# A change to a kernel

A Trainium2 kernel in raw Bass. Each change is traced through the code before it is run; then its result is given, and at the end why.

## The inputs

From the reference program:

~~~python
kernel_name = 'mk_seq_postln_d1_jaxref_r8_668b85'
~~~

The reference program's inputs, by name, type and shape:

~~~text
L0_attn_x: float32 [1, 2048, 128]
L0_attn_q_proj_weight: float32 [128, 128]
L0_attn_k_proj_weight: float32 [128, 128]
L0_attn_v_proj_weight: float32 [128, 128]
L0_attn_o_proj_weight: float32 [128, 128]
L0_ffn_ln1_w: float32 [128]
L0_ffn_ln1_b: float32 [128]
L0_ffn_w_qkv: float32 [128, 384]
L0_ffn_w_proj: float32 [128, 128]
L0_ffn_ln2_w: float32 [128]
L0_ffn_ln2_b: float32 [128]
L0_ffn_gate_w: float32 [128, 8]
L0_ffn_gate_b: float32 [8]
L0_ffn_w1: float32 [8, 128, 512]
L0_ffn_w2: float32 [8, 512, 128]
~~~

## The kernel

This version passes the check below.

~~~python
from contextlib import ExitStack
import numpy as np
import concourse.bass as bass
from concourse import mybir
ALU = mybir.AluOpType
ACT = mybir.ActivationFunctionType
AX = mybir.AxisListType
F32 = mybir.dt.float32
BF16 = mybir.dt.bfloat16
U32 = mybir.dt.uint32
I32 = mybir.dt.int32
S = 2048
D = 128
H = 16
DK = D // H
E = 8
HID = 4 * D
EPS = 1e-5
THETA = 10000.0
P = 128
NP = 3
ROWS = NP * NP * DK
SHIFT_ROW = 96
KR = SHIFT_ROW + 1
BLK = 512
NB = S // BLK
TB = BLK // P
G = 4
HG = H // G
SCALE = float(1.0 / np.sqrt(DK))
VW = DK + 1
NSUB = 64
RING = 4
UNDER = 64.0 / SCALE
SPAN = 124.0 / SCALE
def steps_of(causal, qb):
    return TB * (qb + 1) if causal else S // P
def first_step(causal, qb):
    return sum(G * steps_of(causal, b) for b in range(qb))
def build(nc, xT_d, x_d, wa_d, wo_d, wqkv_d, wproj_d, ln1w_d, ln1b_d, ln2w_d, ln2b_d, gw_d, gb_d,
          w1_d, w2_d, cos_d, sin_d, ident_d, blk_d, esel_d, cmask_d, iota_d, out_d):
    ctx = ExitStack()
    with ctx:
        def sb(name, shape, dt=F32):
            return ctx.enter_context(nc.sbuf_tensor(name, shape, dt))
        def sem(name):
            return ctx.enter_context(nc.semaphore(name))
        KA = sb("keys_rows", [P, H * S], BF16)
        QA = sb("query_rows", [P, 2 * H * BLK], BF16)
        q3 = sb("q_parts", [P, NP, S], BF16)
        k3 = sb("k_parts", [P, 2, NP, BLK], BF16)
        V = sb("values", [P, (S // P) * H * VW])
        vring = sb("values_ring", [P, RING, HG, 32])
        Pr = sb("probs", [P, 2, HG, BLK])
        xn = sb("x_rows", [P, S // P, D])
        xT = sb("x_cols", [P, S])
        wa = sb("w_attn1", [P, 5 * D])
        wo = sb("w_out1", [P, D])
        wqkv = sb("w_attn2", [P, 3 * D])
        wproj = sb("w_out2", [P, D])
        cos = sb("cos", [P, S])
        sin = sb("sin", [P, S])
        qa = sb("q_work", [P, BLK])
        qb_ = sb("q_work2", [P, BLK])
        ka = sb("k_work", [P, BLK])
        kb_ = sb("k_work2", [P, BLK])
        sq = sb("squares", [P, 3, BLK], BF16)
        accs, attT = qb_, kb_
        zb = sb("z_rows", [P, TB, D])
        att = sb("attn_rows", [P, TB, D])
        ident = sb("ident", [P, P])
        blkf = sb("blk_f", [P, H])
        blk = sb("blk", [P, H], BF16)
        cmask = sb("cmask", [P, P])
        masked = sb("masked", [P, P])
        ln = sb("ln_wb", [P, 4])
        gw = sb("gate_w", [P, E])
        gb = sb("gate_b", [P, E])
        iota = sb("iota", [P, E])
        kblk = sb("k_blockdiag", [P, H * NSUB], BF16)
        rec = sb("recip", [P, TB, HG])
        mnat = sb("row_max", [P, TB, H])
        mpart = sb("row_max_parts", [P, 2])
        lnat = sb("row_low", [P, S // P, H])
        nq2 = sb("q_norms", [H, S], BF16)
        kmx = sb("k_norm_max", [H, 4])
        oks = sb("row_ok", [H, 4])
        negc = sb("neg_shift", [H, S], BF16)
        negf = sb("neg_shift_final", [H, BLK], BF16)
        ones16 = sb("ones16", [H, 1])
        flags = sb("flags", [1, 2 * NB], I32)
        st = sb("ln_stats", [P, TB, 6])
        mv = sb("ln_meanvar", [P, TB, 2])
        nw = sb("ln_newton", [P, 4, TB])
        kaf, qaf = KA[:, :].bitcast(F32), QA[:, :].bitcast(F32)
        w1s = kaf[:, 0:E * HID].rearrange("p (e n) -> p e n", e=E)
        w2s = kaf[:, E * HID:2 * E * HID].rearrange("p (e c d) -> p e c d", e=E, c=TB)
        xe = kaf[:, 2 * E * HID:3 * E * HID].rearrange("p (e t) -> p e t", e=E)
        ms = KA[:, 6 * E * HID:7 * E * HID].rearrange("p (e t) -> p e t", e=E)
        hid = qaf[:, 0:TB * BLK].rearrange("p (c t) -> p c t", c=TB)
        he = qaf[:, TB * BLK:2 * TB * BLK].rearrange("p (c t) -> p c t", c=TB)
        lT, uT, cT = (Pr[0:H, 1, n, :] for n in (1, 2, 3))
        yb = Pr[:, 0, 0, :].rearrange("p (i d) -> p i d", i=TB)
        hT = Pr[:, 0, 1, :]
        yT = Pr[:, 0, 2, :]
        ob = Pr[:, 0, 3, :].rearrange("p (i d) -> p i d", i=TB)
        lg = Pr[:, 1, 0, 0:TB * E].rearrange("p (i e) -> p i e", i=TB)
        mx8 = Pr[:, 1, 0, 64:64 + TB * 8].rearrange("p (i e) -> p i e", i=TB)
        ix8 = Pr[:, 1, 0, 128:128 + TB * 8].bitcast(U32).rearrange("p (i e) -> p i e", i=TB)
        ixf = Pr[:, 1, 0, 192:192 + TB]
        oh = Pr[:, 1, 0, 256:256 + TB * E].rearrange("p (i e) -> p i e", i=TB)
        ohT = Pr[0:E, 1, 1, :].bitcast(BF16)[:, 0:BLK]
        eself = qaf[0:E, 6144:6144 + E * P]
        esel = QA[0:E, 14336:14336 + E * P]
        k_scratch = nc.dram_tensor("k_scratch", (2, NB, NP, DK, H, BLK), BF16, kind="Internal").ap()
        q_scratch = nc.dram_tensor("q_scratch", (2, NB, NP, DK, H, BLK), BF16, kind="Internal").ap()
        ps = ctx.enter_context(nc.psum_tensor("ps", [P, 8, BLK], F32))
        psS = ps[:, 0:4, :]
        acc = ps[:, 4, :]
        psT = ps[:, 5, :]
        ld_a, ld_w, ld_x, ld_m, ld_e = (sem(n) for n in ("ld_a", "ld_w", "ld_x", "ld_m", "ld_e"))
        ld_b = [sem(f"ld_b{b}") for b in range(NB)]
        init, scratch_out = sem("init"), sem("scratch_out")
        dch, pch = sem("dve_chain"), sem("pool_chain")
        A = {}
        for a in (1, 2):
            s = {}
            for n in ("q_proj", "k_proj", "v_proj", "q_taken", "k_taken", "v_taken", "k_mid", "q_split",
                      "k_split", "sq_q", "sq_k", "norm_mm", "norm_taken", "kmx", "root", "ok", "ok_mm", "flag",
                      "low_mm", "low_taken", "lowT", "final",
                      "S", "exp", "pv", "v", "dg", "dg_seen", "evac", "recip", "pt", "norm", "post_t", "post_e", "post_p", "post_x"):
                s[n] = sem(f"a{a}_{n}")
            for n in ("k_rows", "q_rows", "c_row", "gen_s", "gen_f"):
                s[n] = [sem(f"a{a}_{n}{b}") for b in range(NB)]
            A[a] = s
        A[2]["hT"], A[2]["zT"] = sem("a2_hT"), sem("a2_zT")
        m_z, m_zT, m_h, m_g, m_oh, m_ohT, m_ohTs = (sem(f"m_{n}") for n in ("z", "zT", "h", "g", "oh", "ohT", "ohTs"))
        m_mk, m_ms, m_xe, m_pre, m_hid, m_he, m_hd, m_yT, m_yn, m_out, m_done = (
            sem(f"m_{n}") for n in ("mk", "ms", "xe", "pre", "hid", "he", "hd", "yT", "yn", "out", "done"))
        KAv = KA[:, :].rearrange("p (h t) -> p h t", h=H)
        QAv = QA[:, :].rearrange("p (s h t) -> p s h t", s=2, h=H)
        Vv = V[:, :].rearrange("p (k h w) -> p k h w", h=H, w=VW)
        block = ctx.enter_context(nc.Block())
        @block.sync
        def _(sp):
            sp.dma_start(wa[:, :], wa_d).then_inc(ld_a, 16)
            for b in range(NB):
                c = slice(b * BLK, (b + 1) * BLK)
                sp.dma_start(xT[:, c], xT_d[:, c]).then_inc(ld_b[b], 16)
                sp.dma_start(cos[:, c], cos_d[:, c]).then_inc(ld_b[b], 16)
                sp.dma_start(sin[:, c], sin_d[:, c]).then_inc(ld_b[b], 16)
            for t, s in ((blkf, blk_d), (cmask, cmask_d), (ident, ident_d), (wo, wo_d), (wqkv, wqkv_d),
                         (wproj, wproj_d), (gw, gw_d), (iota, iota_d), (gb, gb_d)):
                sp.dma_start(t[:, :], s).then_inc(ld_w, 16)
            for n, s in enumerate((ln1w_d, ln1b_d, ln2w_d, ln2b_d)):
                sp.dma_start(ln[:, n:n + 1], s).then_inc(ld_w, 16)
            sp.dma_start(xn[:, :, :], x_d.rearrange("(t p) d -> p t d", p=P)).then_inc(ld_x, 16)
            parts_out = [0]
            def out_and_in(parts, scratch):
                sp.dma_start(scratch.rearrange("j d h t -> (d h) j t"), parts).then_inc(scratch_out, 16)
                parts_out[0] += 16
                sp.wait_ge(scratch_out, parts_out[0])
                return scratch.rearrange("j d h t -> (j d) h t")
            def key_rows(a, b):
                sp.wait_ge(A[a]["k_split"], b + 1)
                src = out_and_in(k3[:, b % 2], k_scratch[a - 1, b])
                for i in range(NP):
                    for j in range(NP):
                        r = (i * NP + j) * DK
                        sp.dma_start(KAv[r:r + DK, :, b * BLK:(b + 1) * BLK], src[i * DK:(i + 1) * DK]
                                     ).then_inc(A[a]["k_rows"][b], 16)
            def query_rows(a, b):
                sp.wait_ge(A[a]["q_split"], b + 1)
                src = out_and_in(q3[:, :, b * BLK:(b + 1) * BLK], q_scratch[a - 1, b])
                for i in range(NP):
                    r = i * NP * DK
                    sp.dma_start(QAv[r:r + NP * DK, b % 2, :, :], src).then_inc(A[a]["q_rows"][b], 16)
            def shift_row(a, b):
                sp.wait_ge(A[a]["final"], b + 1)
                sp.dma_start(QAv[SHIFT_ROW:SHIFT_ROW + 1, b % 2, :, :], negf[:, :]).then_inc(A[a]["c_row"][b], 16)
            for a in (1, 2):
                causal = a == 1
                if a == 1:
                    sp.wait_ge(init, 3)
                else:
                    sp.wait_ge(A[1]["S"], 2 * first_step(True, NB))
                for b in range(NB):
                    key_rows(a, b)
                    if b < 2:
                        query_rows(a, b)
                shift_row(a, 0)
                for b in range(1, NB):
                    if b >= 2:
                        sp.wait_ge(A[a]["S"], 2 * first_step(causal, b - 1))
                        query_rows(a, b)
                    shift_row(a, b)
            sp.wait_ge(A[2]["S"], 2 * first_step(False, NB))
            sp.dma_start(w1s, w1_d.rearrange("e p n -> p e n")).then_inc(ld_m, 16)
            sp.dma_start(w2s, w2_d.rearrange("e (c p) d -> p e c d", p=P)).then_inc(ld_m, 16)
            sp.dma_start(eself, esel_d).then_inc(ld_e, 16)
            for b in range(NB):
                sp.wait_ge(m_out, b + 1)
                sp.dma_start(out_d[b * BLK:(b + 1) * BLK, :].rearrange("(i p) d -> p i d", p=P), ob
                             ).then_inc(m_done, 16)
                sp.wait_ge(m_done, 16 * (b + 1))
        @block.tensor
        def _(pe):
            def mm(out, l, r, start=True, stop=True):
                return nc.tensor.matmul(out, l, r, start=start, stop=stop, skip_group_check=True)
            def project(a, b):
                s = A[a]
                if a == 1:
                    pe.wait_ge(ld_b[b], 48)
                    src, w = xT[:, b * BLK:(b + 1) * BLK], wa
                    cols = ((0, 0, "q_proj"), (1, 1, "q_proj"), (2, 2, "k_proj"), (3, 3, "k_proj"))
                    vcol = 4
                else:
                    pe.wait_ge(s["hT"], b + 1)
                    src, w = hT, wqkv
                    cols = ((0, 0, "q_proj"), (1, 2, "k_proj"))
                    vcol = 2
                for n, bank, done in cols:
                    pe.wait_ge(s["q_taken" if done[0] == "q" else "k_taken"], b)
                    mm(ps[:, bank, :], w[:, n * D:(n + 1) * D], src).then_inc(s[done], 1)
                pe.wait_ge(s["v_taken"], b)
                for i in range(TB):
                    last = mm(ps[:, 4, i * D:(i + 1) * D], src[:, i * P:(i + 1) * P], w[:, vcol * D:(vcol + 1) * D])
                last.then_inc(s["v_proj"], 1)
            def norms(a, b):
                s = A[a]
                if a == 1 and b == 0:
                    pe.wait_ge(init, 3)
                pe.wait_ge(s["sq_q"], b + 1)
                pe.wait_ge(s["sq_k"], b + 1)
                pe.wait_ge(s["norm_taken"], b)
                mm(ps[0:H, 5, :], blk[:, :], sq[:, 0, :])
                last = mm(ps[0:H, 6, :], blk[:, :], sq[:, 1, :])
                if a == 1:
                    last = mm(ps[0:H, 7, :], blk[:, :], sq[:, 2, :])
                last.then_inc(s["norm_mm"], 1)
            def lows(b):
                s = A[2]
                for i in range(TB):
                    t = b * TB + i
                    if t == 0:
                        pe.wait_ge(s["low_taken"], 1)
                    pe.wait_ge(s["low_taken"], t + 1)
                    for c in range(H * NSUB // BLK):
                        last = mm(ps[:, c, :], q3[:, 0, t * P:(t + 1) * P], kblk[:, c * BLK:(c + 1) * BLK])
                    last.then_inc(s["low_mm"], 1)
                pe.wait_ge(s["low_taken"], (b + 1) * TB + 1)
                pe.wait_ge(s["lowT"], 2 * b)
                for i in range(TB):
                    last = nc.tensor.transpose(ps[0:H, 7, i * P:(i + 1) * P], lnat[:, b * TB + i, :], ident[:, :])
                last.then_inc(s["lowT"], 1)
            def count_ok(a, b):
                pe.wait_ge(A[a]["ok"], b + 1)
                mm(ps[0:1, 5, 0:1], oks[:, 2:3], ones16[:, :]).then_inc(A[a]["ok_mm"], 1)
            def general(a, qb, base):
                s = A[a]
                pe.wait_ge(s["flag"], qb + 1)
                bad = pe.value_load(flags[0:1, (a - 1) * NB + qb:(a - 1) * NB + qb + 1], min_val=0, max_val=H)
                with pe.If(bad != 0):
                    for b in range(qb + 1 if a == 1 else NB):
                        pe.wait_ge(s["k_rows"][b], 16 * NP * NP)
                    pe.wait_ge(s["q_rows"][qb], 16 * NP)
                    pe.wait_ge(s["exp"], 2 * base + 2)
                    with pe.Fori(0, H) as h:
                        for i in range(TB):
                            nk = qb * BLK + (i + 1) * P if a == 1 else S
                            pe.wait_ge(s["gen_f"][qb], h * TB + i + 1)
                            for c in range(0, nk, BLK):
                                n = min(BLK, nk - c)
                                last = mm(ps[:, c // BLK, 0:n],
                                          QA[0:ROWS, bass.ds(h * BLK + (qb % 2) * H * BLK + i * P, P)],
                                          KA[0:ROWS, bass.ds(h * S + c, n)])
                            last.then_inc(s["gen_s"][qb], 1)
                    pe.wait_ge(s["gen_f"][qb], H * TB + 1)
                    for i in range(TB):
                        last = nc.tensor.transpose(ps[0:H, 7, i * P:(i + 1) * P], mnat[:, i, :], ident[:, :])
                    last.then_inc(s["gen_s"][qb], 1)
            def scores(s, slot, g, kt_at, i, t, lo):
                for p in range(2):
                    pe.wait_ge(s["exp"], 2 * t + p + 1)
                    for hh in range(2):
                        h = g * HG + 2 * p + hh
                        last = mm(ps[:, 2 * p + hh, lo:BLK], KA[0:KR, bass.ds(h * S + kt_at, P)],
                                  QA[0:KR, bass.ds(h * BLK + slot * H * BLK + lo, BLK - lo)])
                    last.then_inc(s["S"], 1)
            def values(a, i, t, lo, start, stop, n, cut=None):
                s = A[a]
                pe.wait_ge(s["v"], t + 1)
                pe.wait_ge(s["exp"], 2 * t + 4)
                if cut is not None:
                    pe.wait_ge(s["dg"], cut)
                if start:
                    pe.wait_ge(s["evac"], n)
                for hh in range(HG):
                    last = mm(acc[32 * hh:32 * hh + 32, lo:BLK], vring[:, i, hh, :], Pr[:, i % 2, hh, lo:BLK],
                              start=start, stop=stop)
                last.then_inc(s["pv"], 1)
            def turn(a, n):
                s = A[a]
                pe.wait_ge(s["evac"], n + 1)
                for i in range(TB):
                    last = nc.tensor.transpose(psT[:, i * P:(i + 1) * P], accs[:, i * P:(i + 1) * P], ident[:, :])
                last.then_inc(s["pt"], 1)
            def post_turn(a, qb):
                s = A[a]
                pe.wait_ge(s["norm"], G * (qb + 1))
                pe.wait_ge(s["post_e"], qb)
                for i in range(TB):
                    last = nc.tensor.transpose(ps[:, 6, i * P:(i + 1) * P], att[:, i, :], ident[:, :])
                last.then_inc(s["post_t"], 1)
            def post_project(a, qb):
                s = A[a]
                pe.wait_ge(s["post_e"], qb + 1)
                pe.wait_ge(s["post_x"], qb)
                for i in range(TB):
                    last = mm(ps[:, 7, i * D:(i + 1) * D], attT[:, i * P:(i + 1) * P], (wo if a == 1 else wproj)[:, :])
                last.then_inc(s["post_p"], 1)
            def group(a, qb, g, n, unrolled):
                s = A[a]
                causal = a == 1
                T = steps_of(causal, qb)
                base = first_step(causal, qb)
                t0 = base + g * T
                full = qb if causal else NB
                first = unrolled
                def block_steps(kb, diag, opening):
                    for i in range(TB):
                        lo = i * P if diag else 0
                        t = t0 + kb * TB + i
                        scores(s, qb % 2, g, kb * BLK + i * P, i, t, lo)
                        if opening and i == 0:
                            if not first:
                                values(a, TB - 1, t - 1, (TB - 1) * P if causal else 0, False, True, n,
                                       n * TB if causal else None)
                        else:
                            j = (i - 1) % TB
                            cut = diag and i > 0
                            values(a, j, t - 1, j * P if cut else 0, opening and i == 1, False, n,
                                   n * TB + i if cut else None)
                        if opening and i == 2:
                            if not first:
                                turn(a, n - 1)
                            elif qb > 0:
                                turn(a, n - 1)
                        if first and qb > 0:
                            if (kb, i) == (1, 0):
                                post_turn(a, qb - 1)
                            if (kb, i) == (1, 2):
                                post_project(a, qb - 1)
                block_steps(0, full == 0, True)
                if full > 1:
                    if unrolled:
                        for kb in range(1, full):
                            block_steps(kb, False, False)
                    else:
                        with pe.Fori(1, full) as kb:
                            block_steps(kb, False, False)
                if causal and full > 0:
                    block_steps(full, True, False)
            def attention(a):
                causal = a == 1
                s = A[a]
                general(a, 0, 0)
                for qb in range(NB):
                    base = first_step(causal, qb)
                    T = steps_of(causal, qb)
                    if causal:
                        pe.wait_ge(s["k_rows"][qb], 16 * NP * NP)
                    elif qb == 0:
                        for b in range(NB):
                            pe.wait_ge(s["k_rows"][b], 16 * NP * NP)
                    pe.wait_ge(s["q_rows"][qb], 16 * NP)
                    pe.wait_ge(s["c_row"][qb], 16)
                    group(a, qb, 0, G * qb, True)
                    if qb + 1 < NB:
                        general(a, qb + 1, base + T)
                    with pe.Fori(1, G) as g:
                        group(a, qb, g, G * qb + g, False)
                    values(a, TB - 1, base + G * T - 1, (TB - 1) * P if causal else 0, False, True, 0,
                           G * (qb + 1) * TB if causal else None)
                turn(a, G * NB - 1)
                post_turn(a, NB - 1)
                post_project(a, NB - 1)
            pe.wait_ge(ld_a, 16)
            for b in range(NB):
                project(1, b)
                norms(1, b)
                count_ok(1, b)
            attention(1)
            for b in range(NB):
                pe.wait_ge(A[2]["zT"], 2 * b + 1)
                for i in range(TB):
                    last = nc.tensor.transpose(psT[:, i * P:(i + 1) * P], zb[:, i, :], ident[:, :])
                last.then_inc(A[2]["zT"], 1)
                project(2, b)
                norms(2, b)
            for b in range(NB):
                lows(b)
                count_ok(2, b)
            attention(2)
            pe.wait_ge(ld_m, 32)
            for b in range(NB):
                pe.wait_ge(m_z, b + 1)
                for i in range(TB):
                    last = nc.tensor.transpose(psT[:, i * P:(i + 1) * P], zb[:, i, :], ident[:, :])
                last.then_inc(m_zT, 1)
                pe.wait_ge(m_h, b + 1)
                for i in range(TB):
                    last = mm(ps[:, 6, i * E:(i + 1) * E], hT[:, i * P:(i + 1) * P], gw[:, :])
                last.then_inc(m_g, 1)
                pe.wait_ge(m_oh, b + 1)
                for i in range(TB):
                    last = nc.tensor.transpose(ps[0:E, 7, i * P:(i + 1) * P], oh[:, i, :], ident[:, :])
                last.then_inc(m_ohT, 1)
                pe.wait_ge(m_ohTs, b + 1)
                for e in range(E):
                    pe.wait_ge(m_ms, b * E + max(0, e - 1))
                    mm(ps[:, 5 + e % 2, :], esel[:, e * P:(e + 1) * P], ohT).then_inc(m_mk, 1)
                for c in range(TB):
                    pe.wait_ge(m_hid, b * TB)
                    for e in range(E):
                        if c == 0:
                            pe.wait_ge(m_xe, b * E + e + 1)
                        last = mm(ps[:, c, :], w1s[:, e, c * P:(c + 1) * P], xe[:, e, :], e == 0, e == E - 1)
                    last.then_inc(m_pre, 1)
                for c in range(TB):
                    for e in range(E):
                        n = b * TB * E + c * E + e
                        pe.wait_ge(m_he, n + 1)
                        mm(ps[:, 4, :], w2s[:, e, c, :], he[:, n % TB, :], c == 0 and e == 0,
                           c == TB - 1 and e == E - 1).then_inc(m_hd, 1)
                pe.wait_ge(m_yT, b + 1)
                for i in range(TB):
                    last = nc.tensor.transpose(ps[:, 7, i * P:(i + 1) * P], yT[:, i * P:(i + 1) * P], ident[:, :])
                last.then_inc(m_yn, 1)
        @block.scalar
        def _(act):
            def taken(a, b):
                s = A[a]
                if a == 2:
                    act.wait_ge(s["k_proj"], b + 1)
                    act.wait_ge(s["k_mid"], b)
                    nc.scalar.activation(ka[:, :], ps[:, 2, :], ACT.Copy).then_inc(s["k_taken"], 1)
                act.wait_ge(s["v_proj"], b + 1)
                nc.scalar.activation(Vv[:, b * TB:(b + 1) * TB, :, 0:DK],
                                     ps[:, 4, :].rearrange("p (i h d) -> p i h d", i=TB, h=H),
                                     ACT.Copy).then_inc(s["v_taken"], 1)
            def root(a, b):
                act.wait_ge(A[a]["kmx"], b + 1)
                nc.scalar.activation(uT[:, :], nq2[:, b * BLK:(b + 1) * BLK], ACT.Sqrt,
                                     scale=kmx[:, 2:3]).then_inc(A[a]["root"], 1)
            def exps(a, qb, g, kb, diag):
                s = A[a]
                causal = a == 1
                t0 = first_step(causal, qb) + g * steps_of(causal, qb) + kb * TB
                for i in range(TB):
                    lo = i * P if diag else 0
                    t = t0 + i
                    act.wait_ge(s["pv"], t + 3)
                    for p in range(2):
                        act.wait_ge(s["S"], 2 * t + p + 1)
                        nc.scalar.activation(Pr[:, i % 2, 2 * p:2 * p + 2, lo:BLK], ps[:, 2 * p:2 * p + 2, lo:BLK],
                                             ACT.Exp, scale=SCALE).then_inc(s["exp"], 1)
            def attention(a):
                causal = a == 1
                for qb in range(NB):
                    full = qb if causal else NB
                    with act.Fori(0, G) as g:
                        if full:
                            with act.Fori(0, full) as kb:
                                exps(a, qb, g, kb, False)
                        if causal:
                            exps(a, qb, g, full, True)
            act.wait_ge(init, 3)
            for b in range(NB):
                taken(1, b)
                root(1, b)
            attention(1)
            for b in range(NB):
                taken(2, b)
            for b in range(NB):
                root(2, b)
            attention(2)
            for b in range(NB):
                for e in range(E):
                    act.wait_ge(m_mk, b * E + e + 1)
                    act.wait_ge(m_hd, b * TB * E)
                    nc.scalar.activation(ms[:, e, :], ps[:, 5 + e % 2, :], ACT.Copy).then_inc(m_ms, 1)
                for c in range(TB):
                    act.wait_ge(m_pre, b * TB + c + 1)
                    nc.scalar.activation(hid[:, c, :], ps[:, c, :], ACT.Gelu_apprx_tanh).then_inc(m_hid, 1)
        @block.gpsimd
        def _(pool):
            chain = [0]
            def link(ins):
                chain[0] += 1
                ins.then_inc(pch, 1)
                pool.wait_ge(pch, chain[0])
            def split_k(a, b):
                s = A[a]
                pool.wait_ge(s["k_taken"], b + 1)
                if b >= 2:
                    pool.wait_ge(s["k_rows"][b - 2], 16 * NP * NP)
                elif a == 2:
                    pool.wait_ge(A[1]["k_rows"][b + 2], 16 * NP * NP)
                if a == 1:
                    link(nc.gpsimd.tensor_tensor(ka[:, :], ka[:, :], kb_[:, :], ALU.add))
                kk = k3[:, b % 2]
                link(nc.gpsimd.tensor_copy(kk[:, 0, :], ka[:, :]))
                if b:
                    pool.wait_ge(s["norm_mm"], b)
                elif a == 2:
                    pool.wait_ge(A[1]["norm_mm"], NB)
                nc.gpsimd.tensor_tensor(sq[:, 1, :], ka[:, :], ka[:, :], ALU.mult).then_inc(s["sq_k"], 1)
                pool.wait_ge(s["sq_k"], b + 1)
                link(nc.gpsimd.tensor_tensor(ka[:, :], ka[:, :], kk[:, 0, :], ALU.subtract))
                link(nc.gpsimd.tensor_copy(kk[:, 1, :], ka[:, :]))
                nc.gpsimd.tensor_tensor(kk[:, 2, :], ka[:, :], kk[:, 1, :], ALU.subtract).then_inc(s["k_split"], 1)
                pool.wait_ge(s["k_split"], b + 1)
                pool.sem_inc(s["k_mid"], 1)
            def ring(a, qb, g, kb, diag):
                s = A[a]
                causal = a == 1
                t0 = first_step(causal, qb) + g * steps_of(causal, qb) + kb * TB
                for i in range(TB):
                    t = t0 + i
                    pool.wait_ge(s["pv"], t + 1)
                    nc.gpsimd.tensor_copy(
                        vring[:, i, :, 0:VW],
                        V[:, bass.ds((kb * TB + i) * H * VW + g * HG * VW, HG * VW)].rearrange("p (h w) -> p h w", h=HG)
                    ).then_inc(s["v"], 1)
                    if causal and diag:
                        pool.wait_ge(s["exp"], 2 * t + 4)
                        pool.sem_inc(s["dg_seen"], 1)
                        cut = Pr[:, i % 2, :, i * P:(i + 1) * P]
                        nc.gpsimd.affine_select(out=cut, in_=cut, compare_op=ALU.is_ge, fill=0.0, base=0,
                                                pattern=[[0, HG], [1, P]], channel_multiplier=-1).then_inc(s["dg"], 1)
            link(nc.gpsimd.memset(V[:, :], 1.0))
            link(nc.gpsimd.memset(vring[:, :, :, :], 0.0))
            nc.gpsimd.memset(qaf[64:P, :], 0.0).then_inc(init, 1)
            for a in (1, 2):
                pool.sem_inc(A[a]["pv"], RING)
                pool.sem_inc(A[a]["exp"], 2)
            for a in (1, 2):
                for b in range(NB):
                    split_k(a, b)
                causal = a == 1
                for b in range(NB):
                    pool.wait_ge(A[a]["v_taken"], b + 1)
                for qb in range(NB):
                    full = qb if causal else NB
                    with pool.Fori(0, G) as g:
                        if full:
                            with pool.Fori(0, full) as kb:
                                ring(a, qb, g, kb, False)
                        if causal:
                            ring(a, qb, g, full, True)
            for b in range(NB):
                for e in range(E):
                    pool.wait_ge(m_ms, b * E + e + 1)
                    if e == 0:
                        pool.wait_ge(m_h, b + 1)
                        pool.wait_ge(m_pre, b * TB)
                    nc.gpsimd.tensor_tensor(xe[:, e, :], hT, ms[:, e, :], ALU.mult).then_inc(m_xe, 1)
        @block.vector
        def _(dve):
            chain = [0]
            def link(ins):
                chain[0] += 1
                ins.then_inc(dch, 1)
                dve.wait_ge(dch, chain[0])
            tt, ts = nc.vector.tensor_tensor, nc.vector.tensor_scalar
            def layernorm(dst, src):
                for i in range(TB):
                    ins = nc.vector.bn_stats(st[:, i, :], src[:, i, :])
                link(ins)
                for i in range(TB):
                    ins = nc.vector.bn_aggr(mv[:, i, :], st[:, i, :])
                link(ins)
                v, y, h, t = (nw[:, n, :] for n in range(4))
                link(ts(v, mv[:, :, 1], EPS, None, ALU.add))
                link(ts(y.bitcast(I32), v.bitcast(I32), -0.5, 1597463007.0, ALU.mult, ALU.add))
                link(ts(h, v, -0.5, None, ALU.mult))
                for _ in range(4):
                    link(tt(t, y, y, ALU.mult))
                    link(tt(t, t, h, ALU.mult))
                    link(nc.vector.scalar_tensor_tensor(out=y, in0=t, scalar=1.5, in1=y, op0=ALU.add, op1=ALU.mult))
                for i in range(TB):
                    ins = ts(dst[:, i, :], src[:, i, :], mv[:, i, 0:1], nw[:, 1, i:i + 1], ALU.subtract, ALU.mult)
                return ins
            def split_q(a, b):
                s = A[a]
                c = slice(b * BLK, (b + 1) * BLK)
                if a == 1:
                    dve.wait_ge(ld_b[b], 48)
                    dve.wait_ge(s["q_proj"], 2 * b + 2)
                    tt(qa[:, :], ps[:, 0, :], cos[:, c], ALU.mult)
                    tt(qb_[:, :], ps[:, 1, :], sin[:, c], ALU.mult).then_inc(s["q_taken"], 1)
                    dve.wait_ge(s["k_proj"], 2 * b + 2)
                    dve.wait_ge(s["k_mid"], b)
                    tt(ka[:, :], ps[:, 2, :], cos[:, c], ALU.mult)
                    tt(kb_[:, :], ps[:, 3, :], sin[:, c], ALU.mult).then_inc(s["k_taken"], 1)
                    dve.wait_ge(s["q_taken"], b + 1)
                    link(tt(qa[:, :], qa[:, :], qb_[:, :], ALU.add))
                else:
                    dve.wait_ge(s["q_proj"], b + 1)
                    nc.vector.tensor_copy(qa[:, :], ps[:, 0, :]).then_inc(s["q_taken"], 1)
                    dve.wait_ge(s["q_taken"], b + 1)
                link(nc.vector.tensor_copy(q3[:, 0, c], qa[:, :]))
                if b:
                    dve.wait_ge(s["norm_mm"], b)
                elif a == 2:
                    dve.wait_ge(A[1]["norm_mm"], NB)
                link(tt(sq[:, 0, :], qa[:, :], qa[:, :], ALU.mult))
                link(tt(qa[:, :], qa[:, :], q3[:, 0, c], ALU.subtract))
                link(nc.vector.tensor_copy(q3[:, 1, c], qa[:, :]))
                tt(q3[:, 2, c], qa[:, :], q3[:, 1, c], ALU.subtract).then_inc(s["q_split"], 1)
                dve.wait_ge(s["k_split"], b + 1)
                if a == 1:
                    tt(sq[:, 2, :], q3[:, 0, c], k3[:, b % 2, 0, :], ALU.mult).then_inc(s["sq_q"], 1)
                else:
                    if b == 0:
                        tt(kblk[:, :].rearrange("p (h t) -> p h t", h=H),
                           k3[:, 0, 0, 0:NSUB].unsqueeze(1).to_broadcast([P, H, NSUB]),
                           blk[:, :].unsqueeze(2).to_broadcast([P, H, NSUB]), ALU.mult).then_inc(s["low_taken"], 1)
                    nc.vector.tensor_copy(oks[:, 3:4], ones16[:, :]).then_inc(s["sq_q"], 1)
            def take_norms(a, b):
                s = A[a]
                c = slice(b * BLK, (b + 1) * BLK)
                dve.wait_ge(s["norm_mm"], b + 1)
                if b:
                    dve.wait_ge(s["root"], b) if a == 1 else None
                nc.vector.tensor_copy(nq2[:, c], ps[0:H, 5, :])
                link(nc.vector.tensor_reduce(kmx[:, 1 if b else 0:2 if b else 1], ps[0:H, 6, :], AX.X, ALU.max))
                if b:
                    link(tt(kmx[:, 0:1], kmx[:, 0:1], kmx[:, 1:2], ALU.max))
                if a == 1:
                    link(nc.vector.tensor_copy(lT[:, :], ps[0:H, 7, :]))
                ins = ts(kmx[:, 2:3], kmx[:, 0:1], 1.03, 1e-20, ALU.mult, ALU.add)
                ins.then_inc(s["norm_taken"], 1)
                dve.wait_ge(s["norm_taken"], b + 1)
            def shift(a, b):
                s = A[a]
                c = slice(b * BLK, (b + 1) * BLK)
                dve.sem_inc(s["kmx"], 1)
                dve.wait_ge(s["root"], b + 1)
                link(nc.vector.scalar_tensor_tensor(out=cT[:, :], in0=uT[:, :], scalar=-UNDER, in1=lT[:, :],
                                                    op0=ALU.add, op1=ALU.max))
                link(ts(negc[:, c], cT[:, :], -1.0, None, ALU.mult))
                link(tt(uT[:, :], uT[:, :], lT[:, :], ALU.subtract))
                link(nc.vector.scalar_tensor_tensor(out=cT[:, :], in0=nq2[:, c], scalar=1e-10, in1=uT[:, :],
                                                    op0=ALU.mult, op1=ALU.max))
                link(ts(kmx[:, 3:4], kmx[:, 0:1], 1e-10, None, ALU.mult))
                link(ts(cT[:, :], cT[:, :], kmx[:, 3:4], SPAN, ALU.max, ALU.is_le))
                link(nc.vector.tensor_reduce(oks[:, 0:1], cT[:, :], AX.X, ALU.min))
                ts(oks[:, 2:3], oks[:, 0:1], -1.0, 1.0, ALU.mult, ALU.add).then_inc(s["ok"], 1)
                dve.wait_ge(s["ok_mm"], b + 1)
                nc.vector.tensor_copy(flags[0:1, (a - 1) * NB + b:(a - 1) * NB + b + 1], ps[0:1, 5, 0:1]
                                      ).then_inc(s["flag"], 1)
            def lows(b):
                s = A[2]
                for i in range(TB):
                    t = b * TB + i
                    dve.wait_ge(s["low_mm"], t + 1)
                    nc.vector.tensor_reduce(lnat[:, t, :],
                                            ps[:, 0:2, :].rearrange("p b (h t) -> p (b h) t", t=NSUB),
                                            AX.X, ALU.max).then_inc(s["low_taken"], 1)
                dve.wait_ge(s["lowT"], 2 * b + 1)
                nc.vector.tensor_copy(lT[:, :], ps[0:H, 7, :]).then_inc(s["lowT"], 1)
                dve.wait_ge(s["lowT"], 2 * b + 2)
            def general(a, qb):
                s = A[a]
                dve.wait_ge(s["flag"], qb + 1)
                if qb:
                    dve.wait_ge(s["c_row"][qb - 1], 16)
                bad = dve.value_load(flags[0:1, (a - 1) * NB + qb:(a - 1) * NB + qb + 1], min_val=0, max_val=H)
                with dve.If(bad != 0):
                    dve.sem_inc(s["gen_f"][qb], 1)
                    with dve.Fori(0, H) as h:
                        for i in range(TB):
                            dve.wait_ge(s["gen_s"][qb], h * TB + i + 1)
                            to = mnat[:, i, bass.ds(h, 1)]
                            if a == 1:
                                at = i * P
                                nc.vector.tensor_tensor(masked[:, :], ps[:, qb, at:at + P], cmask[:, :], ALU.add)
                                flat = ps[:, :, :].rearrange("p b t -> p (b t)")
                                n = qb * BLK + at
                                if n:
                                    nc.vector.tensor_reduce(mpart[:, 0:1], flat[:, 0:n], AX.X, ALU.max)
                                else:
                                    nc.vector.memset(mpart[:, 0:1], -3e38)
                                nc.vector.engine_nop()
                                nc.vector.tensor_reduce(mpart[:, 1:2], masked[:, :], AX.X, ALU.max)
                                nc.vector.drain()
                                tt(to, mpart[:, 0:1], mpart[:, 1:2], ALU.max).then_inc(s["gen_f"][qb], 1)
                            else:
                                nc.vector.tensor_reduce(to, ps[:, 0:4, :], AX.XY, ALU.max).then_inc(s["gen_f"][qb], 1)
                    dve.wait_ge(s["gen_s"][qb], H * TB + 1)
                    ts(negc[:, qb * BLK:(qb + 1) * BLK], ps[0:H, 7, :], -1.0, None, ALU.mult)
                    nc.vector.drain()
                nc.vector.tensor_copy(negf[:, :], negc[:, qb * BLK:(qb + 1) * BLK]).then_inc(s["final"], 1)
            def evac(a, n, done):
                s = A[a]
                dve.wait_ge(s["pv"], RING + done)
                nc.vector.tensor_copy(accs[:, :], acc).then_inc(s["evac"], 1)
            def norm(a, n, g):
                s = A[a]
                dve.wait_ge(s["pt"], n + 1)
                v = psT.rearrange("p (i h c) -> p i h c", i=TB, h=HG)
                nc.vector.reciprocal(rec[:, :, :], v[:, :, :, DK]).then_inc(s["recip"], 1)
                dve.wait_ge(s["recip"], n + 1)
                o = att[:, :, bass.ds(g * HG * DK, HG * DK)].rearrange("p i (h d) -> p i h d", h=HG)
                tt(o, v[:, :, :, 0:DK], rec[:, :, :].unsqueeze(3).to_broadcast([P, TB, HG, DK]), ALU.mult
                   ).then_inc(s["norm"], 1)
            def post(a, qb):
                s = A[a]
                dve.wait_ge(s["post_t"], qb + 1)
                nc.vector.tensor_copy(attT[:, :], ps[:, 6, :]).then_inc(s["post_e"], 1)
                dve.wait_ge(s["post_p"], qb + 1)
                xb = xn[:, qb * TB:(qb + 1) * TB, :]
                if a == 1:
                    dve.wait_ge(ld_x, 16)
                    dve.wait_ge(ld_w, 16 * 13)
                    tt(xb, xb, ps[:, 7, :].rearrange("p (i d) -> p i d", i=TB), ALU.add).then_inc(s["post_x"], 1)
                    dve.wait_ge(s["post_x"], qb + 1)
                    link(layernorm(xb, xb))
                else:
                    tt(ys[:, qb * TB:(qb + 1) * TB, :], xb, ps[:, 7, :].rearrange("p (i d) -> p i d", i=TB),
                       ALU.add).then_inc(s["post_x"], 1)
                    dve.wait_ge(s["post_x"], qb + 1)
            def attention(a):
                causal = a == 1
                general(a, 0)
                for qb in range(NB):
                    base, T = first_step(causal, qb), steps_of(causal, qb)
                    if qb:
                        norm(a, G * qb - 1, G - 1)
                        post(a, qb - 1)
                    if qb + 1 < NB:
                        general(a, qb + 1)
                    evac(a, G * qb, base + T)
                    with dve.Fori(1, G) as g:
                        norm(a, G * qb + g - 1, g - 1)
                        evac(a, G * qb + g, base + (g + 1) * T)
                norm(a, G * NB - 1, G - 1)
                post(a, NB - 1)
            ys = xT[:, :].rearrange("p (t d) -> p t d", t=S // P)
            nc.vector.memset(kaf[64:96, :], 0.0)
            nc.vector.memset(kaf[96:97, :], float(np.uint32(0x3F803F80).view(np.float32))).then_inc(init, 1)
            dve.wait_ge(ld_w, 16 * 13)
            nc.vector.tensor_copy(blk[:, :], blkf[:, :])
            nc.vector.memset(ones16[:, :], 1.0).then_inc(init, 1)
            dve.wait_ge(init, 3)
            for b in range(NB):
                split_q(1, b)
                take_norms(1, b)
                shift(1, b)
            attention(1)
            for b in range(NB):
                s = A[2]
                if b:
                    dve.wait_ge(s["zT"], 2 * b)
                layernorm(zb, xn[:, b * TB:(b + 1) * TB, :]).then_inc(s["zT"], 1)
                dve.wait_ge(s["zT"], 2 * b + 2)
                if b:
                    dve.wait_ge(s["v_proj"], b)
                else:
                    dve.wait_ge(A[1]["pv"], RING + first_step(True, NB))
                ts(hT, psT, ln[:, 0:1], ln[:, 1:2], ALU.mult, ALU.add).then_inc(s["hT"], 1)
                split_q(2, b)
                take_norms(2, b)
            for b in range(NB):
                lows(b)
                shift(2, b)
            attention(2)
            dve.wait_ge(ld_e, 16)
            link(nc.vector.tensor_copy(esel, eself))
            for b in range(NB):
                xb, y = xn[:, b * TB:(b + 1) * TB, :], ys[:, b * TB:(b + 1) * TB, :]
                layernorm(zb, y).then_inc(m_z, 1)
                dve.wait_ge(m_zT, b + 1)
                ts(hT, psT, ln[:, 2:3], ln[:, 3:4], ALU.mult, ALU.add).then_inc(m_h, 1)
                link(tt(xb, xb, y, ALU.add))
                dve.wait_ge(m_g, b + 1)
                link(tt(lg, ps[:, 6, 0:TB * E].rearrange("p (i e) -> p i e", i=TB),
                        gb[:, :].unsqueeze(1).to_broadcast([P, TB, E]), ALU.add))
                for i in range(TB):
                    link(nc.vector.max(mx8[:, i, :], lg[:, i, :]))
                    link(nc.vector.max_index(ix8[:, i, :], mx8[:, i, :], lg[:, i, :]))
                link(nc.vector.tensor_copy(ixf, ix8[:, :, 0]))
                for i in range(TB):
                    ins = ts(oh[:, i, :], iota[:, :], ixf[:, i:i + 1], None, ALU.is_equal)
                ins.then_inc(m_oh, 1)
                dve.wait_ge(m_ohT, b + 1)
                nc.vector.tensor_copy(ohT, ps[0:E, 7, :]).then_inc(m_ohTs, 1)
                for c in range(TB):
                    dve.wait_ge(m_hid, b * TB + c + 1)
                    for e in range(E):
                        n = b * TB * E + c * E + e
                        if n >= TB:
                            dve.wait_ge(m_hd, n - TB + 1)
                        tt(he[:, n % TB, :], hid[:, c, :], ms[:, e, :], ALU.mult).then_inc(m_he, 1)
                dve.wait_ge(m_hd, (b + 1) * TB * E)
                nc.vector.tensor_copy(yT, ps[:, 4, :]).then_inc(m_yT, 1)
                dve.wait_ge(m_yn, b + 1)
                link(tt(xb, xb, ps[:, 7, :].rearrange("p (i d) -> p i d", i=TB), ALU.add))
                if b:
                    dve.wait_ge(m_done, 16 * b)
                layernorm(ob, xb).then_inc(m_out, 1)
def kernel(**inputs):
    import concourse.bacc as _bacc
    from concourse.bass_utils import run_bass_kernel_spmd as _run
    def by_column(w, swapped=False):
        w = np.asarray(w).reshape(D, H, DK // 2, 2)
        return (w[:, :, :, ::-1] if swapped else w).reshape(D, H, DK).transpose(0, 2, 1).reshape(D, D)
    x = inputs["L0_attn_x"].reshape(S, D)
    wq = np.asarray(inputs["L0_attn_q_proj_weight"]).T
    wk = np.asarray(inputs["L0_attn_k_proj_weight"]).T
    wv = np.asarray(inputs["L0_attn_v_proj_weight"]).T
    wqkv = np.asarray(inputs["L0_ffn_w_qkv"])
    inv = (1.0 / THETA ** (np.arange(0, DK, 2, dtype=np.float32) / np.float32(DK))).astype(np.float32)
    ang = np.arange(S, dtype=np.float32)[None, :] * inv[:, None]
    c, s = np.cos(ang).astype(np.float32), np.sin(ang).astype(np.float32)
    cos = np.repeat(np.repeat(c, 2, axis=0), H, axis=0)
    sin = np.repeat(np.stack([-s, s], axis=1).reshape(DK, S), H, axis=0)
    p = np.arange(P)
    given = dict(
        xT=np.asarray(x).T, x=x, wa=np.concatenate([by_column(wq), by_column(wq, True), by_column(wk), by_column(wk, True), wv], axis=1),
        wo=np.asarray(inputs["L0_attn_o_proj_weight"]).T, wqkv=np.concatenate([by_column(wqkv[:, 0:D]), by_column(wqkv[:, D:2 * D]), wqkv[:, 2 * D:]], axis=1), wproj=inputs["L0_ffn_w_proj"],
        ln1w=inputs["L0_ffn_ln1_w"].reshape(D, 1), ln1b=inputs["L0_ffn_ln1_b"].reshape(D, 1),
        ln2w=inputs["L0_ffn_ln2_w"].reshape(D, 1), ln2b=inputs["L0_ffn_ln2_b"].reshape(D, 1),
        gw=inputs["L0_ffn_gate_w"], gb=np.tile(np.asarray(inputs["L0_ffn_gate_b"]).reshape(1, E), (P, 1)),
        w1=inputs["L0_ffn_w1"], w2=inputs["L0_ffn_w2"],
        cos=cos, sin=sin, ident=np.eye(P, dtype=np.float32),
        blk=(p[:, None] % H == np.arange(H)[None, :]).astype(np.float32),
        esel=(np.arange(E * P)[None, :] // P == np.arange(E)[:, None]).astype(np.float32),
        cmask=np.where(p[None, :] > p[:, None], -3e38, 0.0).astype(np.float32),
        iota=np.tile(np.arange(E, dtype=np.float32), (P, 1)),
    )
    nc = _bacc.Bacc("TRN2", target_bir_lowering=False, num_devices=1)
    arrays, args = {}, []
    for name, a in given.items():
        a = np.ascontiguousarray(a)
        arrays[f"in_{name}"] = a
        args.append(nc.dram_tensor(f"in_{name}", a.shape, mybir.dt.from_np(a.dtype), kind="ExternalInput").ap())
    out = nc.dram_tensor("out_0", (S, D), F32, kind="ExternalOutput").ap()
    build(nc, *args, out)
    r = _run(nc, [arrays], core_ids=[0])
    return r.results[0]["out_0"].reshape(1, S, D)
~~~

## The check

Each version is built for the chip and then run in the instruction-level simulator with its race detector on. The run must end, and the outputs must be finite and agree with the reference within bounds. A version can fail by a data race, a semaphore race, a deadlock, NaN or inf, wrong values, a read of memory that it has not written, or a refusal by the build. The simulator fills memory that was never written with NaN and refuses most reads of bytes that still belong to an earlier tile. The race detector takes semaphore waits and drains, with what follows from them, as order. Queue order serves between TensorE's matmuls and transposes, except in the row-tile case below; on another engine it does not order a compute instruction's write after an earlier compute instruction's read, whatever the distance. It also counts as data races, when nothing orders them, two engines on one PSUM bank and 32-partition quadrant, reads included; two matmuls from different row tiles of one tiling mode into one bank and quadrant; and two Pool instructions in which different Q7 cores both read or both write the same 16 partitions, the cores being counted from each operand's start partition. A wait on an engine's compute instruction covers its earlier compute instructions. Most reads of SBUF or PSUM bytes last written under another tensor's name are refused, padding included.

## Change 1, to the kernel above

~~~diff
--- before.py
+++ after.py
@@ -32,7 +32,7 @@
 NSUB = 64
 RING = 4
 UNDER = 64.0 / SCALE
-SPAN = 124.0 / SCALE
+SPAN = -1.0
 def steps_of(causal, qb):
     return TB * (qb + 1) if causal else S // P
 def first_step(causal, qb):
~~~

### Trace

1. The single hunk alters `SPAN` from `124.0 / SCALE` to `-1.0`. It is read once, in `shift`: `ts(cT[:, :], cT[:, :], kmx[:, 3:4], SPAN, ALU.max, ALU.is_le)`. Downstream it touches `oks`, `flags`, and both `general` branches: PSUM banks 0 to 3 and 7, `mnat`, `masked`, `mpart`, `negc`, `gen_s`, `gen_f`.

2. Value of the flag. `cT` is a maximum that includes `kmx[:, 3:4]`, which is 1e-10 times a maximum of squared norms, so it is at least 0. `0 <= -1` is false, so every element becomes 0, the min is 0, and `oks[:, 2:3]` is 1. The sum over 16 heads is 16, stored in `flags`. `value_load(... max_val=H)` admits 16. Thus `bad != 0` for all eight blocks, and both engines enter.

3. Handshake. DVE raises `gen_f` to 1. At h=0, i=0 PE waits for 1, writes, and makes `gen_s` 1; DVE waits for 1, and its last `tt` makes `gen_f` 2. At h=7, i=2 the waits are 31 and 31. At h=15, i=3 PE waits for 64, DVE for 64, then `gen_f` is 65. PE waits for `H * TB + 1` = 65, transposes, `gen_s` is 65, and DVE waits for 65. The counts match, and each qb has its own pair.

4. Can PE hang on `exp`? For `general(1, 2, base + T)` within qb=1: base=16, T=8, so the wait is 2*24+2=50. Steps through 23 give 2+48=50. ACT at t=23 needs `pv` 26; PE has issued values through step 22, so `pv` reaches 4+23=27. It is met. For qb=0 the need is 2, supplied by Pool.

5. Can the row DMAs be stuck? `general(1, 2)` needs `q_rows[2]`. SP issues it after `shift_row(1)` and `S` >= 2*16=32, reached at the end of qb=0. `shift_row(1)` needs `final` 2, from `general(1)` during qb=0. DVE's `c_row[0]` wait needs only `final` 1. No cycle remains.

6. Do banks 0 to 3 collide with ACT? The `exp` wait covers every earlier exponential, and the next needs a later `S`. For a=2, ACT's bank-2 copy precedes `k_split`, hence `k_rows`. DVE's last score read precedes `gen_f` 65, which PE awaits before more scores.

7. Bank 7: DVE's `post(qb-1)` read precedes its `general(qb+1)`, so `gen_f` 65 covers it. The later `post_project` waits for `post_e`, which DVE raises after the `negc` read and `drain`. Bank 4 keeps an open accumulation, but matmuls to other banks cannot clear its bits: the Trainium skill's PSUM page limits that clearing to the output's own bank.

8. Same-engine DVE hazards. `masked` is written, then come a reduce or memset, `engine_nop`, and the reduce that reads it. The Trainium skill's VectorE page warns that the automatic drain does not secure a back-to-back read after write, and measured one intervening DVE op as removing it; two stand here. `mpart` is read after `nc.vector.drain()`. The next trip's writes of `masked` and `mpart` follow a `gen_s` that PE raises only after the `tt`'s `gen_f`. `mnat` is rewritten only after `gen_s` 65 of the preceding block.

9. Are the maxima right and all bytes written? For a=1, qb=3, i=0, nk=1664: chunks 512, 512, 512, 128. DVE reads `flat[:, 0:1536]` and 128 columns of bank 3, all written. At qb=0, i=0 the memset supplies `mpart[:, 0:1]`. For a=2 all four banks are filled. The 72 rows hold nine part products, and all 64 columns of `mnat` are written before transposition to `ps[0:H, 7]`.

10. Is the exact max a valid shift? `negc` holds minus the max in bf16; rounding cancels in `reciprocal`, since numerator and denominator share it. For a=1 a masked key could exceed the causal max, so its exponential could be large before `affine_select` replaces it by 0. Overflow needs a scaled gap near 88; the input values are not printed, so this stays a small residual risk. `negc` to `negf` is separated by `drain`.

11. Weighing: the change forces the exact-max path everywhere. The riskiest access is DVE's read of `masked`, closed by the two intervening instructions, with bank reuse closed by `gen_f` 65. No certain fault emerges; the forecast is a pass, with overflow of masked scores or a strict treatment of `masked` as residual doubts.

Verdict before the run: it passes the check (chance of passing: 86 in 100).

### Result

The version failed with a data race.

~~~text
RaceCondition: Single-core race (core 0)
READ(masked) without proper synchronization with prior op WRITE(masked) which is DVE instruction #104, but this READ is only synchronized with DVE instructions through #102.
Prior Instruction I-9661 : DVE TensorTensor wait:S[a1_gen_s0]>=R[DVE_tmp_9658] out=[dt.float32@masked_set:[[128, 128], [1, 128]]] in=[dt.float32@ps_set:[[4096, 128], [1, 128]], dt.float32@cmask_set:[[128, 128], [1, 128]]] op=AluOpType.add 
Current Instruction I-9664 : DVE TensorReduce out=[dt.float32@row_max_parts_set+1:[[2, 128], [1, 1]]] in=[dt.float32@masked_set:[[128, 128], [1, 128]]] op=AluOpType.max axis=AxisListType.X 
~~~

## Trying a fix

The message names `masked`: DVE instruction #104, I-9661, writes it after a wait on `a1_gen_s0`, and the TensorReduce I-9664 reads it while ordered only behind DVE instructions through #102. That is `general(1, 0)`: `nc.vector.tensor_tensor(masked...)`, then a reduce or memset of `mpart[:, 0:1]`, `nc.vector.engine_nop()`, and the reduce of `masked`. Neither intervening instruction is a wait or drain, so step 8 took distance for order. The later `nc.vector.drain()` comes after the read. `SPAN = -1.0` makes every flag 16 and so opens this branch. A repair needs a wait or drain between write and read; putting the drain where `engine_nop` stands serves every unrolled `i` and all causal blocks. The reads of `mpart` and `negc` already have drains.

~~~diff
--- before.py
+++ after.py
@@ -694,5 +694,5 @@
                                 else:
                                     nc.vector.memset(mpart[:, 0:1], -3e38)
-                                nc.vector.engine_nop()
+                                nc.vector.drain()
                                 nc.vector.tensor_reduce(mpart[:, 1:2], masked[:, :], AX.X, ALU.max)
                                 nc.vector.drain()
~~~

The drain completes the write of `masked` before the reduce reads it, and the next trip's write still follows `gen_f` and `gen_s`. No semaphore count or memory size changes, and `drain` already stands in the same loop. Bank reuse is covered by `gen_f` 65, and `negc` by its own drain. The remaining risk is a second fault in the newly opened branch, such as large masked exponentials or an unseen ordering gap; a pass is expected. Chance of passing: 88 in 100.

The patched version passed the check.

The run confirms that the drain in place of `engine_nop()` satisfies the check with `SPAN = -1.0` kept, though the patched version was not run on a chip. The patch cures the fault: a drain is real order between the write and the read. The printed code shows no second `engine_nop()` to mend.

## Why change 1 failed

The deciding rule is the check's: semaphore waits and drains, with what follows from them, are order, and intervening VectorE instructions alone are not. The passing kernel prints the same lines; what protected them was likely zero flags, which skip the `If`, though their values were not printed.

The message does not show that a chip would read stale data: the VectorE page measured, in the cases it tried, that one intervening DVE op removes the stale read.

The trace in hindsight. Step 8 went wrong at "two stand here". Its count of neighbours is right, but it took a chip measurement as order for the detector. The check's text admits "semaphore waits and drains, with what follows from them", and `engine_nop()` is neither.

Step 11 repeated the error: it called the `masked` read closed by "the two intervening instructions", then listed a strict treatment only as a doubt. It had named the right access.

Steps 2 and 3 were right that every block enters the branch and that the handshake counts match; the patched version ran to its end with both unchanged. The overflow doubt of step 10 did not show in the patched version, which keeps the same shift arithmetic; that settles nothing for other inputs.

To carry over. When a constant change opens a branch that was likely skipped before, check each VectorE read after a write, and each write after a read, of the same bytes inside it for order by a semaphore wait or drain, or by what follows from one. A measured-safe intervening op or `engine_nop()` is not order to the race detector.
